# Conditioned convolution, ternary gated feed-forward, token mixing and top-two expert routing

A Trainium2 kernel in raw Bass, and a series of changes to it. Each change is traced through the code, then its result is given.

The kernel runs five hand-written engine programs plus DMAs, ordered against one another by counting semaphores, with many SBUF buffers placed over one another at fixed offsets. TensorE computes a convolution in eight groups of 128 columns, expands ternary weights into tables, runs a gated feed-forward over two halves of the tokens, and forms the token mixing, gate logits and slot positions. ScalarE and VectorE evacuate the PSUM banks, and GpSimd makes the low part `y0lo` of the hi/lo split of the convolution output. In the expert phase, SP loads weights and records into rings of four, GpSimd gathers rows of `y_tab` and scatters weighted results into `picked`, and overflow chunks run in a second loop whose trip count is read from `todo`. VectorE finally adds the two picked rows of each token to `acc`, which SP stores.

## The inputs

The reference program's inputs, by name, type and shape:

~~~text
x: float32 [32, 32, 512]
cond_128: float32 [32, 128]
fside_S_0: float32 [32]
L0_cond_weight: float32 [32, 8, 9]
L0_cond_c_weight: float32 [32, 128]
L0_ffn_w_gate: float32 [8, 170, 64]
L0_ffn_w_up: float32 [8, 170, 64]
L0_ffn_w_down: float32 [8, 64, 170]
L1_cond_W0: float32 [128, 128]
L1_cond_b0: float32 [128]
L1_cond_W1: float32 [128, 128]
L1_cond_b1: float32 [128]
L1_cond_W2: float32 [128, 8]
L1_cond_b2: float32 [8]
L1_cond_weight: float32 [8, 32, 32, 1]
L1_cond_bias_k: float32 [8, 32]
L1_ffn_gate_w: float32 [32, 512]
L1_ffn_expert_w: float32 [32, 512, 512]
L1_ffn_expert_b: float32 [32, 512]
~~~

## The kernel

This version passes the check below.

~~~python
import concourse.bass as bass
from concourse import mybir
from contextlib import ExitStack
F32 = mybir.dt.float32
F32R = mybir.dt.float32r
BF16 = mybir.dt.bfloat16
I32 = mybir.dt.int32
U32 = mybir.dt.uint32
ALU = mybir.AluOpType
ACT = mybir.ActivationFunctionType
AX = mybir.AxisListType
P = 128
NB, CH, D = 32, 32, 512
TOK = NB * CH
NT = TOK // P
NPT = P // CH
R = D // P
TAPS = 9
QW = P + 2
OCT = 8
IN8, HID8, OUT8 = D // OCT, 170, D // OCT
OB = P // OCT
HC = -(-HID8 // OB)
HALF = TOK // 2
TPH = NT // 2
BW = HC * IN8
KC = 8
E = 32
DC = D // P
U = 4
G0 = E // U
CHUNKS = TOK // P
XMAX = 16
PADROW = 1 << 20
C_ID, C_IO, C_MK, C_TRI, C_THR, C_ONE = 0, 128, 160, 164, 196, 204
CF_W = C_ONE + P
B_UP, B_ONE = 0, P
CB_W = 2 * P
def build_adaln_ffn(nc, a):
    ctx = ExitStack()
    with ctx:
        def dram(name, shape, dt):
            return nc.dram_tensor(name, shape, dt, kind="Internal").ap()
        y_tab = dram("y_tab", (TOK, D), F32)
        slots = dram("slots", ((CHUNKS + 1) * P * E, 4), I32)
        picked = dram("picked", (2 * TOK, D), F32)
        slots_v = slots.rearrange("(c p e) w -> c p e w", p=P, e=E)
        cur = [-(-nc.sbuf_base // 32) * 32]
        def region(size):
            at = cur[0]
            cur[0] += -(-size // 32) * 32
            assert cur[0] <= nc.sbuf_usable_end, (cur[0], nc.sbuf_usable_end)
            return at
        def put(name, shape, dt, at):
            return nc.alloc_sbuf_tensor_at(name, shape, dt, offset=at)
        def own(name, shape, dt):
            n = 4 if dt != BF16 else 2
            for s in shape[1:]:
                n *= s
            return put(name, shape, dt, region(n))
        class Cursor:
            def __init__(self, at, size):
                self.at, self.end = at, at + size
            def put(self, name, shape, dt):
                n = 4 if dt != BF16 else 2
                for s in shape[1:]:
                    n *= s
                t = put(name, shape, dt, self.at)
                self.at += -(-n // 32) * 32
                assert self.at <= self.end, name
                return t
        MB = R * HC * P * 4
        YB = R * TOK * 4
        r_m = region(2 * MB)
        mg = put("mg", [P, R, HC, P], F32R, r_m)
        mu = put("mu", [P, R, HC, P], F32R, r_m + MB)
        r_y = region(2 * YB)
        y0hi = put("y0hi", [P, R, TOK], F32R, r_y)
        y0lo = put("y0lo", [P, R, TOK], F32R, r_y + YB)
        md = own("md", [P, HC, D], F32R)
        r_h = region(2 * HC * HALF * 4)
        hhi = put("hhi", [P, HC, HALF], F32R, r_h)
        hlo = put("hlo", [P, HC, HALF], F32R, r_h + HC * HALF * 4)
        acc = own("acc", [P, NT, D], F32)
        r_w = region((U - 1) * DC * D * 4)
        r_t = region(4 * D * 4)
        stmp = put("stmp", [P, 2, D], F32, r_t)
        htmp = put("htmp", [P, 2, D], F32, r_t + 2 * D * 4)
        r_yr = region(2 * D * 4)
        yv = put("yv", [P, 2, D], F32, r_yr)
        yT = own("yT", [P, DC, P], F32)
        su = Cursor(r_h, 2 * HC * HALF * 4)
        xp = su.put("xp", [P, NB, QW], F32)
        base = su.put("base", [P, 3, BW], F32)
        wc = su.put("wc", [P, 3, P], F32)
        cb = su.put("cb", [P, NB, CH], F32)
        diag = su.put("diag", [NB, NB, CH], F32)
        sel = su.put("sel", [NB, NT, P], F32)
        perm = su.put("perm", [P, OCT, P], BF16)
        wrep = su.put("wrep", [P, CH, KC], F32)
        prod = su.put("prod", [P, CH, KC], F32)
        w0s = su.put("w0s", [P, P], F32)
        w1s = su.put("w1s", [P, P], F32)
        cond, h1, h2 = (su.put(n, [P, NB], F32) for n in ("cond", "h1", "h2"))
        cwt, aggt = (su.put(n, [P, CH], F32) for n in ("cwt", "aggt"))
        w2s, bkr = (su.put(n, [P, KC], F32) for n in ("w2s", "bkr"))
        tern = put("tern", [P, 3, BW], BF16, r_t)
        low = put("low", [P, BW], F32, r_t + 3 * BW * 2)
        convt = put("convt", [P, 2, R, P], F32, r_yr)
        ex = Cursor(r_m, 2 * MB)
        wring = [put(f"wring{i}", [P, DC, D], F32, r_w + i * DC * D * 4) for i in range(U - 1)]
        wring.append(ex.put("wring_last", [P, DC, D], F32))
        yg = [ex.put(f"yg{i}", [P, D], F32) for i in range(U)]
        xT = [ex.put(f"xT{i}", [P, DC, P], F32) for i in range(2)]
        res = [ex.put(f"res{i}", [P, D], F32) for i in range(U)]
        fin = put("fin", [P, 2, NT, D], F32, r_y)
        cf = own("cf", [P, CF_W], F32)
        cbf = own("cbf", [P, CB_W], BF16)
        eb = own("eb", [E, D], F32)
        bd = own("bd", [P, NT, P], F32)
        gwt = own("gwt", [P, DC, E], F32)
        rec = own("rec", [P, NT, 2, 4], I32)
        rect = [own(f"rect{i}", [P, 4], I32) for i in range(U)]
        amat = own("amat", [P, NT, E], BF16)
        b01 = own("b01", [P, 2], F32)
        rows = own("rows", [1, CH + KC], F32)
        att = own("att", [NB, KC], F32)
        sm = own("sm", [NB, 4], F32)
        attx = own("attx", [P, NT, KC], F32)
        aggb = own("aggb", [P, NT], F32)
        asum = own("asum", [P, 3], F32)
        wsc = own("wsc", [P, 3], F32)
        thr = own("thr", [P, 3], F32)
        nthr = own("nthr", [P, 3], F32)
        sud = own("sud", [P, 1], F32)
        lg = own("lg", [P, E], F32)
        mx = own("mx", [P, 8], F32)
        ix = own("ix", [P, 8], U32)
        ixf = own("ixf", [P, 2], F32)
        oh = own("oh", [P, 2, E], F32)
        gap = own("gap", [P, 1], F32)
        th = own("th", [P, 1], F32)
        comb = own("comb", [P, E], F32)
        junk = own("junk", [P, E], F32)
        sidf = own("sidf", [P, 2], F32)
        sid = own("sid", [P, NT, 2], I32)
        combT = own("combT", [E, P], F32)
        cnt = own("cnt", [E, 1], F32)
        more = own("more", [E, 1], F32)
        incl = own("incl", [E, 1], F32)
        before = own("before", [E, XMAX], F32)
        lst = own("lst", [1, 2 * XMAX + 1 + XMAX], F32)
        todo = own("todo", [1, 2 * XMAX + 1], I32)
        bank = [ctx.enter_context(nc.psum_tensor(f"bank{i}", [P, 512], F32)) for i in range(8)]
        CONV = bank[0:2]
        CBB = bank[2:4]
        PG, PU = bank[2:4], bank[5:7]
        PD = (bank[4], bank[7])
        G, UU, DN = bank[0:2], bank[2:4], bank[5:7]
        BY, BT = bank[4], bank[7]
        XT, RS = bank[0:2], bank[2:4]
        def sem(name):
            return ctx.enter_context(nc.semaphore(name))
        consts_in, conds_in, base_in, rest_in = (sem(s) for s in ("consts_in", "conds_in", "base_in", "rest_in"))
        xp_in = [sem(f"xp_in{g}") for g in range(NT)]
        acc_in = sem("acc_in")
        pads_in = sem("pads_in")
        w_in = [sem(f"w_in{u}") for u in range(U)]
        dve_chain, act_chain = sem("dve_chain"), sem("act_chain")
        ctx_mm, diag_done, cb_mm, cb_done = (sem(s) for s in ("ctx_mm", "diag_done", "cb_mm", "cb_done"))
        h1_mm, h1_done, h2_mm, h2_done = (sem(s) for s in ("h1_mm", "h1_done", "h2_mm", "h2_done"))
        att_mm, att_max, att_exp, att_done = (sem(s) for s in ("att_mm", "att_max", "att_exp", "att_done"))
        attx_mm, attx_done, bd_done = (sem(s) for s in ("attx_mm", "attx_done", "bd_done"))
        asum_done, scale_mm, tern_done = (sem(s) for s in ("asum_done", "scale_mm", "tern_done"))
        pg_mm, pg_done, pu_mm, pu_done, pd_mm, pd_done = (sem(s) for s in ("pg_mm", "pg_done", "pu_mm", "pu_done", "pd_mm", "pd_done"))
        conv_mm, convt_done, y0hi_done, y0lo_done = (sem(s) for s in ("conv_mm", "convt_done", "y0hi_done", "y0lo_done"))
        g_mm, u_mm, silu_done, h_done, hhi_done, hlo_done = (sem(s) for s in ("g_mm", "u_mm", "silu_done", "h_done", "hhi_done", "hlo_done"))
        d_mm, acc_done = sem("d_mm"), sem("acc_done")
        y_mm, y_done, yt_mm, yt_done, lg_mm = (sem(s) for s in ("y_mm", "y_done", "yt_mm", "yt_done", "lg_mm"))
        y_stored = [sem(f"y_stored{i}") for i in range(2)]
        gap_done, th_done, choice_done, pos_mm, slots_done, combt_done, eb_mm, acc2_done = (
            sem(s) for s in ("gap_done", "th_done", "choice_done", "pos_mm", "slots_done", "combt_done", "eb_mm", "acc2_done"))
        recs_out = sem("recs_out")
        cnt_mm, more_done, incl_mm, before_done, list_mm, todo_done = (
            sem(s) for s in ("cnt_mm", "more_done", "incl_mm", "before_done", "list_mm", "todo_done"))
        rec_in = [sem(f"rec_in{u}") for u in range(U)]
        yg_in = [sem(f"yg_in{u}") for u in range(U)]
        res_out = [sem(f"res_out{u}") for u in range(U)]
        yg_zero, pool_steps = sem("yg_zero"), sem("pool_steps")
        xt_mm, xt_done, r_mm, res_done = (sem(s) for s in ("xt_mm", "xt_done", "r_mm", "res_done"))
        fin_in = [sem(f"fin_in{j}") for j in range(NT)]
        out_done, out_stored = sem("out_done"), sem("out_stored")
        ident = cf[:, C_ID:C_ID + P]
        iota = cf[:, C_IO:C_IO + E]
        bmask = cf[:, C_MK:C_MK + NPT]
        ones = cf[:, C_ONE:C_ONE + P]
        NCONST, NCOND, NREST = 5, 11, 5
        block = ctx.enter_context(nc.Block())
        def down_parts(g):
            return () if g < 2 else (g - 2,) if g < NT - 1 else range(NT - 3, OCT)
        @block.sync
        def _(sp):
            sp.dma_start(cond[:], a["condT"]).then_inc(conds_in, 16)
            sp.dma_start(cwt[:], a["cwT"]).then_inc(conds_in, 16)
            sp.dma_start(rows[:], a["rows"]).then_inc(conds_in, 16)
            sp.dma_start(cf[:], a["cf"]).then_inc(consts_in, 16)
            sp.dma_start(xp[:, 0:NPT], a["xp"][:, 0:NPT]).then_inc(xp_in[0], 16)
            sp.dma_start(base[:], a["base"]).then_inc(base_in, 16)
            for g in range(1, NT):
                sp.dma_start(xp[:, NPT * g:NPT * (g + 1)], a["xp"][:, NPT * g:NPT * (g + 1)]).then_inc(xp_in[g], 16)
            sp.dma_start(acc[:], a["x"].rearrange("(j p) d -> p j d", p=P)).then_inc(acc_in, 16)
            sp.dma_start(slots.rearrange("(p n) w -> p (n w)", p=P), a["pads"].to_broadcast([P, a["pads"].shape[1]])).then_inc(pads_in, 16)
            def load_w(i, e, u):
                sp.dma_start(wring[u][:], a["w"][bass.ds(e, 1)].rearrange("a p c d -> p (a c) d")).then_inc(w_in[u], 16)
            for u in range(U - 1):
                load_w(u, u, u)
            def store_y(j):
                sp.wait_ge(y_done, j + 1)
                sp.dma_start(y_tab[P * j:P * (j + 1)], yv[:, j % 2]).then_inc(y_stored[j % 2], 16)
            for j in range(TPH):
                store_y(j)
            sp.wait_ge(u_mm, 2 * HC)
            sp.wait_ge(g_mm, 2 * HC)
            load_w(U - 1, U - 1, U - 1)
            for j in range(TPH, NT):
                store_y(j)
            def load_rec(chunk, e, u):
                sp.dma_start(rect[u][:], slots_v[bass.ds(chunk, 1), :, bass.ds(e, 1), :].rearrange("c p e w -> (c p) (e w)")).then_inc(rec_in[u], 16)
            sp.wait_ge(recs_out, 2 * NT * 16)
            for u in range(U):
                load_rec(0, u, u)
            with sp.Fori(1, G0) as g:
                for u in range(U):
                    sp.wait_ge(r_mm, g * U + (u - U + 1))
                    load_w(g * U + u, g * U + u, u)
                    sp.wait_ge(res_out[u], g * 16)
                    load_rec(0, g * U + u, u)
            sp.wait_ge(todo_done, 1)
            bodies = sp.value_load(todo[0:1, 2 * XMAX:2 * XMAX + 1], min_val=0, max_val=XMAX // U)
            with sp.If(bodies > 0):
                with sp.Fori(G0, bodies + G0) as g:
                    for u in range(U):
                        e = sp.value_load(todo[0:1, bass.ds(g * U + (u - E), 1)], min_val=0, max_val=E - 1)
                        c = sp.value_load(todo[0:1, bass.ds(g * U + (u - E + XMAX), 1)], min_val=0, max_val=CHUNKS)
                        sp.wait_ge(r_mm, g * U + (u - U + 1))
                        load_w(None, e, u)
                        sp.wait_ge(res_out[u], g * 16)
                        load_rec(c, e, u)
            for u in range(U):
                sp.wait_ge(res_out[u], (bodies + G0) * 16)
                sp.nop()
            for j in range(NT):
                for k in range(2):
                    sp.dma_start(fin[:, k, j], picked[(k * NT + j) * P:(k * NT + j + 1) * P]).then_inc(fin_in[j], 16)
            for j in range(NT):
                sp.wait_ge(out_done, j + 1)
                sp.dma_start(a["out"][P * j:P * (j + 1)], acc[:, j]).then_inc(out_stored, 16)
            sp.wait_ge(out_stored, NT * 16)
        @block.gpsimd
        def _(pool):
            for g in range(NT):
                pool.wait_ge(y0hi_done, g + 1)
                nc.gpsimd.tensor_tensor(y0lo[:, :, P * g:P * (g + 1)], convt[:, g % 2], y0hi[:, :, P * g:P * (g + 1)].bitcast(F32), ALU.subtract).then_inc(y0lo_done, 1)
            pool.wait_ge(pads_in, 16)
            pool.wait_ge(rest_in, NREST * 16)
            for j in range(NT):
                pool.wait_ge(slots_done, j + 1)
                for k in range(2):
                    pool.indirect_dma_start(out=slots, out_offset=bass.IndirectOffsetOnAxis(ap=sid[:, j, k:k + 1], axis=0),
                                            in_=rec[:, j, k], in_offset=None).then_inc(recs_out, 16)
            pool.wait_ge(g_mm, 2 * HC)
            pool.wait_ge(u_mm, 2 * HC)
            for u in range(U):
                nc.gpsimd.memset(yg[u][:], 0.0).then_inc(yg_zero, 1)
            pool.wait_ge(yg_zero, U)
            for i in range(2):
                pool.wait_ge(y_stored[i], NT // 2 * 16)
            last_token, last_row = pool.to_reg(TOK - 1), pool.to_reg(2 * TOK - 1)
            def gather(g, u, first=False):
                pool.wait_ge(rec_in[u], (g + 1) * 16)
                if not first:
                    pool.wait_ge(xt_mm, g * U + (u - U + 1))
                pool.sem_inc(pool_steps, 1)
                pool.indirect_dma_start(out=yg[u][:], out_offset=None, in_=y_tab,
                                        in_offset=bass.IndirectOffsetOnAxis(ap=rect[u][:, 0:1].bitcast(U32), axis=0),
                                        bounds_check=last_token, oob_is_err=False).then_inc(yg_in[u], 16)
            def scatter(i, u):
                pool.wait_ge(res_done, i + 1)
                pool.sem_inc(pool_steps, 1)
                pool.indirect_dma_start(out=picked, out_offset=bass.IndirectOffsetOnAxis(ap=rect[u][:, 1:2].bitcast(U32), axis=0),
                                        in_=res[u][:], in_offset=None,
                                        bounds_check=last_row, oob_is_err=False).then_inc(res_out[u], 16)
            LAG = 2
            for u in range(U):
                gather(0, u, True)
                if u >= LAG:
                    scatter(u - LAG, u - LAG)
            def body(g):
                for u in range(U):
                    gather(g, u)
                    scatter(g * U + (u - LAG), (u - LAG) % U)
            with pool.Fori(1, G0) as g:
                body(g)
            pool.wait_ge(todo_done, 1)
            bodies = pool.value_load(todo[0:1, 2 * XMAX:2 * XMAX + 1], min_val=0, max_val=XMAX // U)
            with pool.If(bodies > 0):
                with pool.Fori(G0, bodies + G0) as g:
                    body(g)
            for t in range(LAG):
                scatter((bodies + G0) * U + (t - LAG), U - LAG + t)
        @block.scalar
        def _(act):
            chain = [0]
            def link(ins):
                chain[0] += 1
                ins.then_inc(act_chain, 1)
                act.wait_ge(act_chain, chain[0])
            for t, k in ((b01, "b01"), (w0s, "w0"), (w1s, "w1"), (w2s, "w2"), (sel, "sel"), (wrep, "wrep"), (bkr, "bkr"), (gwt, "gwT")):
                act.dma_start(t[:], a[k]).then_inc(conds_in, 16)
            for t, k in ((perm, "perm"), (wc, "wc"), (cbf, "cb"), (eb, "eb")):
                act.dma_start(t[:], a[k]).then_inc(consts_in, 16)
            act.dma_start(rec[:], a["rec"]).then_inc(rest_in, 16 * NREST)
            for hm, bcol, h, hd in ((h1_mm, 0, h1, h1_done), (h2_mm, 1, h2, h2_done)):
                act.wait_ge(hm, 1)
                nc.scalar.activation(h[:], BY[:, NB * bcol:NB * (bcol + 1)], ACT.Gelu, bias=b01[:, bcol:bcol + 1]).then_inc(hd, 1)
                if bcol == 0:
                    act.wait_ge(base_in, 16)
                    for m in range(3):
                        if m:
                            act.wait_ge(asum_done, m)
                        nc.scalar.activation(low[:], base[:, m], ACT.Abs, accum_out=asum[:, m:m + 1]).then_inc(asum_done, 1)
                    act.wait_ge(cb_mm, 1)
                    for h_ in range(2):
                        nc.scalar.activation(cb[:].rearrange("p n c -> p (n c)")[:, 512 * h_:512 * (h_ + 1)], CBB[h_][:], ACT.Copy).then_inc(cb_done, 1)
            act.wait_ge(att_max, 1)
            nc.scalar.activation(att[:], BY[0:NB, 64:64 + KC], ACT.Exp, bias=sm[:, 1:2], accum_out=sm[:, 2:3]).then_inc(att_exp, 1)
            def conv_hi(g):
                act.wait_ge(convt_done, g + 1)
                nc.scalar.activation(y0hi[:, :, P * g:P * (g + 1)], convt[:, g % 2], ACT.Copy).then_inc(y0hi_done, 1)
            def gate_table(k):
                act.wait_ge(pg_mm, k + 1)
                for h_ in range(2):
                    v = nc.scalar.activation(mg[:, 2 * h_:2 * h_ + 2, :, OB * k:OB * (k + 1)],
                                             PG[h_][:, 0:BW // 2].rearrange("p (r c o) -> p r c o", r=2, o=OB), ACT.Copy)
                v.then_inc(pg_done, 1)
            def down_table(k):
                act.wait_ge(pd_mm, k + 1)
                for h_, (c0, c1) in enumerate(((0, 6), (6, HC))):
                    v = nc.scalar.activation(md[:, c0:c1, OUT8 * k:OUT8 * (k + 1)],
                                             PD[h_][:, 0:(c1 - c0) * OUT8].rearrange("p (c o) -> p c o", o=OUT8), ACT.Copy)
                v.then_inc(pd_done, 1)
            for g in range(NT):
                conv_hi(g)
                gate_table(g)
                for k in down_parts(g):
                    down_table(k)
                if g == 1:
                    act.wait_ge(attx_mm, 1)
                    nc.scalar.activation(attx[:].rearrange("p g k -> p (g k)"), BT[:, 64:64 + NT * KC], ACT.Copy).then_inc(attx_done, 1)
            def silu(n):
                act.wait_ge(g_mm, n + 1)
                if n >= 2:
                    act.wait_ge(h_done, n - 1)
                nc.scalar.activation(stmp[:, n % 2], G[n % 2][:], ACT.Silu, scale=wsc[:, 0:1]).then_inc(silu_done, 1)
            def hid_hi(n):
                act.wait_ge(h_done, n + 1)
                nc.scalar.activation(hhi[:, n % HC], htmp[:, n % 2], ACT.Copy).then_inc(hhi_done, 1)
            def y_evac(j):
                act.wait_ge(y_mm, j + 1)
                if j == 0:
                    act.wait_ge(y0lo_done, NT)
                if j >= 2:
                    act.wait_ge(y_stored[j % 2], j // 2 * 16)
                    act.wait_ge(yt_mm, j - 1)
                nc.scalar.activation(yv[:, j % 2], BY[:], ACT.Identity, bias=aggb[:, j:j + 1]).then_inc(y_done, 1)
            def yt_evac(j):
                act.wait_ge(yt_mm, j + 1)
                if j >= 1:
                    act.wait_ge(lg_mm, j)
                nc.scalar.activation(yT[:].rearrange("p c t -> p (c t)"), BT[:], ACT.Copy).then_inc(yt_done, 1)
            def weight_tanh(j):
                act.wait_ge(gap_done, j + 1)
                nc.scalar.activation(th[:], gap[:], ACT.Tanh, scale=0.5).then_inc(th_done, 1)
            act.wait_ge(tern_done, 3)
            for half in range(2):
                for c in range(HC):
                    n = half * HC + c
                    silu(n)
                    if c >= 1:
                        hid_hi(n - 1)
                    if half == 1:
                        j = TPH - 1
                        if c == 0:
                            y_evac(j)
                        if c == 1:
                            yt_evac(j)
                        if c == 3:
                            weight_tanh(j)
                hid_hi(half * HC + HC - 1)
                for t in range(1, TPH + half):
                    j = half * TPH + t - 1
                    y_evac(j)
                    yt_evac(j)
                    weight_tanh(j)
            def evac(i, g, u, first=False):
                act.wait_ge(r_mm, i + 1)
                if not first:
                    act.wait_ge(res_out[u], g * 16)
                nc.scalar.activation(res[u][:], RS[u % 2][:], ACT.Copy, scale=rect[u][:, 2:3].bitcast(F32)).then_inc(res_done, 1)
            for u in range(U):
                act.wait_ge(rec_in[u], 16)
                evac(u, 0, u, True)
            def body(g):
                for u in range(U):
                    act.wait_ge(rec_in[u], (g + 1) * 16)
                    evac(g * U + u, g, u)
            with act.Fori(1, G0) as g:
                body(g)
            act.wait_ge(todo_done, 1)
            bodies = act.value_load(todo[0:1, 2 * XMAX:2 * XMAX + 1], min_val=0, max_val=XMAX // U)
            with act.If(bodies > 0):
                with act.Fori(G0, bodies + G0) as g:
                    body(g)
        @block.vector
        def _(dve):
            chain = [0]
            def link(ins):
                chain[0] += 1
                ins.then_inc(dve_chain, 1)
                dve.wait_ge(dve_chain, chain[0])
            dve.wait_ge(consts_in, NCONST * 16)
            dve.wait_ge(ctx_mm, 1)
            nc.vector.tensor_tensor(diag[:], BT[0:NB, 0:CH].unsqueeze(1).to_broadcast([NB, NB, CH]),
                                    ident[0:NB, 0:NB].unsqueeze(2).to_broadcast([NB, NB, CH]), ALU.mult).then_inc(diag_done, 1)
            dve.wait_ge(scale_mm, 1)
            nc.vector.tensor_scalar(wsc[:], BT[:, 32:35], 1.0 / (OCT * HID8 * IN8), None, ALU.mult).then_inc(dve_chain, 1)
            chain[0] += 1
            dve.wait_ge(dve_chain, chain[0])
            nc.vector.tensor_scalar(thr[:], wsc[:], 0.5, None, ALU.mult).then_inc(dve_chain, 1)
            nc.vector.tensor_scalar(nthr[:], wsc[:], -0.5, None, ALU.mult).then_inc(dve_chain, 1)
            nc.vector.tensor_tensor(sud[:], wsc[:, 1:2], wsc[:, 2:3], ALU.mult).then_inc(dve_chain, 1)
            chain[0] += 3
            dve.wait_ge(dve_chain, chain[0])
            def quantize(m):
                link(nc.vector.tensor_scalar(low[:], base[:, m], nthr[:, m:m + 1], None, ALU.is_lt))
                nc.vector.scalar_tensor_tensor(tern[:, m], base[:, m], thr[:, m:m + 1], low[:], ALU.is_gt, ALU.subtract).then_inc(tern_done, 1)
                dve.wait_ge(tern_done, m + 1)
            def conv_evac(g):
                dve.wait_ge(conv_mm, g + 1)
                if g == 0:
                    dve.wait_ge(cb_done, 2)
                if g >= 2:
                    dve.wait_ge(y0hi_done, g - 1)
                    dve.wait_ge(y0lo_done, g - 1)
                nc.vector.tensor_tensor(convt[:, g % 2].rearrange("p r (n c) -> p r n c", c=CH),
                                        CONV[g % 2][:].rearrange("p (n r c) -> p r n c", n=NPT, c=CH),
                                        cb[:, NPT * g:NPT * (g + 1)].unsqueeze(1).to_broadcast([P, R, NPT, CH]), ALU.add).then_inc(convt_done, 1)
            def up_table(k):
                dve.wait_ge(pu_mm, k + 1)
                for h_ in range(2):
                    v = nc.vector.tensor_copy(mu[:, 2 * h_:2 * h_ + 2, :, OB * k:OB * (k + 1)],
                                              PU[h_][:, 0:BW // 2].rearrange("p (r c o) -> p r c o", r=2, o=OB))
                v.then_inc(pu_done, 1)
            quantize(0)
            quantize(1)
            for g in range(NT):
                conv_evac(g)
                up_table(g)
                if g == 0:
                    quantize(2)
                    dve.wait_ge(att_mm, 1)
                    link(nc.vector.reduce_max(sm[:, 0:1], BY[0:NB, 64:64 + KC], axis=AX.X))
                    nc.vector.tensor_scalar(sm[:, 1:2], sm[:, 0:1], -1.0, None, ALU.mult).then_inc(att_max, 1)
                    dve.wait_ge(att_exp, 1)
                    link(nc.vector.reciprocal(sm[:, 3:4], sm[:, 2:3]))
                    nc.vector.tensor_scalar(att[:], att[:], sm[:, 3:4], None, ALU.mult).then_inc(att_done, 1)
                if g == 1:
                    dve.wait_ge(attx_done, 1)
                    link(nc.vector.tensor_tensor(prod[:, 0:NT, :], attx[:], bkr[:].unsqueeze(1).to_broadcast([P, NT, KC]), ALU.mult))
                    link(nc.vector.tensor_reduce(aggb[:], prod[:, 0:NT, :], AX.X, ALU.add))
                if g >= 1:
                    for t in ((g - 1, NT - 1) if g == NT - 1 else (g - 1,)):
                        link(nc.vector.tensor_tensor(prod[:], wrep[:], attx[:, t].unsqueeze(1).to_broadcast([P, CH, KC]), ALU.mult))
                        link(nc.vector.tensor_reduce(aggt[:], prod[:], AX.X, ALU.add))
                        link(nc.vector.tensor_tensor(bd[:, t].rearrange("p (b o) -> p b o", b=NPT),
                                                     aggt[:].unsqueeze(1).to_broadcast([P, NPT, CH]),
                                                     bmask.unsqueeze(2).to_broadcast([P, NPT, CH]), ALU.mult))
            def hidden(n):
                dve.wait_ge(silu_done, n + 1)
                dve.wait_ge(u_mm, n + 1)
                if n >= 2:
                    dve.wait_ge(hhi_done, n - 1)
                    dve.wait_ge(hlo_done, n - 1)
                nc.vector.tensor_tensor(htmp[:, n % 2], UU[n % 2][:], stmp[:, n % 2], ALU.mult).then_inc(h_done, 1)
            def hid_lo(n):
                dve.wait_ge(hhi_done, n + 1)
                nc.vector.tensor_tensor(hlo[:, n % HC], htmp[:, n % 2], hhi[:, n % HC].bitcast(F32), ALU.subtract).then_inc(hlo_done, 1)
            def acc_evac(j):
                if j == 0:
                    dve.wait_ge(acc_in, 16)
                dve.wait_ge(d_mm, j + 1)
                nc.vector.scalar_tensor_tensor(acc[:, j], DN[j % 2][:], sud[:, 0:1], acc[:, j], ALU.mult, ALU.add).then_inc(acc_done, 1)
            def choose(j):
                dve.wait_ge(lg_mm, j + 1)
                link(nc.vector.tensor_copy(lg[:], BY[:, 0:E]))
                link(nc.vector.max(mx[:], lg[:]))
                nc.vector.tensor_tensor(gap[:], mx[:, 0:1], mx[:, 1:2], ALU.subtract).then_inc(gap_done, 1)
                link(nc.vector.max_index(ix[:], mx[:], lg[:]))
                link(nc.vector.tensor_copy(ixf[:], ix[:, 0:2]))
                for k in range(2):
                    link(nc.vector.tensor_scalar(oh[:, k], iota, ixf[:, k:k + 1], None, ALU.is_equal))
                link(nc.vector.tensor_tensor(amat[:, j], oh[:, 0], oh[:, 1], ALU.add))
            def weigh(j):
                dve.wait_ge(th_done, j + 1)
                for k, s in ((0, 0.5), (1, -0.5)):
                    link(nc.vector.tensor_scalar(rec[:, j, k, 2:3].bitcast(F32), th[:], s, 0.5, ALU.mult, ALU.add))
                link(nc.vector.tensor_scalar(comb[:], oh[:, 0], rec[:, j, 0, 2:3].bitcast(F32), None, ALU.mult))
                nc.vector.scalar_tensor_tensor(comb[:], oh[:, 1], rec[:, j, 1, 2:3].bitcast(F32), comb[:], ALU.mult, ALU.add).then_inc(choice_done, 1)
            def place(j):
                dve.wait_ge(pos_mm, j + 1)
                nc.vector.tensor_copy(combT[:], BY[0:E, 64:64 + P]).then_inc(combt_done, 1)
                link(nc.vector.scalar_tensor_tensor(lg[:], BY[:, E:2 * E], float(E), iota, ALU.mult, ALU.add))
                for k in range(2):
                    link(nc.vector.scalar_tensor_tensor(junk[:], iota, ixf[:, k:k + 1], lg[:], ALU.is_equal, ALU.mult, accum_out=sidf[:, k:k + 1]))
                nc.vector.tensor_copy(sid[:, j], sidf[:]).then_inc(slots_done, 1)
                dve.wait_ge(slots_done, j + 1)
            def add_bias(j):
                dve.wait_ge(eb_mm, j + 1)
                nc.vector.tensor_tensor(acc[:, j], acc[:, j], BT[:], ALU.add).then_inc(acc2_done, 1)
            dve.wait_ge(rest_in, NREST * 16)
            for half in range(2):
                for c in range(HC):
                    n = half * HC + c
                    hidden(n)
                    if c >= 1:
                        hid_lo(n - 1)
                    if half == 1:
                        j = TPH - 1
                        if c == 2:
                            choose(j)
                        if c == 3:
                            weigh(j)
                        if c == 4:
                            place(j)
                        if c == 5:
                            add_bias(j)
                hid_lo(half * HC + HC - 1)
                acc_evac(half * TPH)
                for t in range(1, TPH + half):
                    j = half * TPH + t - 1
                    choose(j)
                    weigh(j)
                    place(j)
                    add_bias(j)
                    if t < TPH:
                        acc_evac(j + 1)
            def xt_evac(i, u, first=False):
                dve.wait_ge(xt_mm, i + 1)
                if not first:
                    dve.wait_ge(r_mm, i - 1)
                nc.vector.tensor_copy(xT[u % 2][:].rearrange("p c t -> p (c t)"), XT[u % 2][:]).then_inc(xt_done, 1)
            xt_evac(0, 0, True)
            xt_evac(1, 1, True)
            dve.wait_ge(cnt_mm, 1)
            link(nc.vector.tensor_copy(cnt[:], BY[0:E, 0:1]))
            nc.vector.tensor_scalar(junk[0:E, 0:8], cf[0:E, C_THR:C_THR + 8], cnt[:, 0:1], 0.0, ALU.is_lt, ALU.add, accum_out=more[:]).then_inc(more_done, 1)
            dve.wait_ge(incl_mm, 1)
            link(nc.vector.tensor_copy(incl[:], BY[0:E, 0:1]))
            nc.vector.tensor_scalar(before[:], iota[0:E, 0:XMAX], incl[:, 0:1], None, ALU.is_ge).then_inc(before_done, 1)
            dve.wait_ge(list_mm, 1)
            ends = lst[:, 2 * XMAX + 1:]
            link(nc.vector.tensor_copy(lst[:, 0:2 * XMAX + 1], BY[0:1, 0:2 * XMAX + 1]))
            link(nc.vector.tensor_scalar(ends, lst[:, 0:XMAX], float(E), None, ALU.is_ge))
            link(nc.vector.tensor_tensor(lst[:, 0:XMAX], lst[:, 0:XMAX], ends, ALU.subtract))
            link(nc.vector.scalar_tensor_tensor(lst[:, XMAX:2 * XMAX], iota[0:1, 0:XMAX], 1.0, lst[:, XMAX:2 * XMAX], ALU.add, ALU.subtract))
            link(nc.vector.scalar_tensor_tensor(junk[0:1, 0:XMAX], ends, float(CHUNKS), lst[:, XMAX:2 * XMAX], ALU.mult, ALU.max))
            link(nc.vector.tensor_copy(lst[:, XMAX:2 * XMAX], junk[0:1, 0:XMAX]))
            link(nc.vector.tensor_scalar(junk[0:1, 0:XMAX // U], cf[0:1, C_IO:C_IO + XMAX:U], lst[:, 2 * XMAX:2 * XMAX + 1], 0.0, ALU.is_lt, ALU.add,
                                         accum_out=lg[0:1, 0:1]))
            nc.vector.tensor_copy(todo[:, 2 * XMAX:2 * XMAX + 1], lg[0:1, 0:1]).then_inc(dve_chain, 1)
            chain[0] += 1
            link(nc.vector.tensor_copy(todo[:, 0:2 * XMAX], lst[:, 0:2 * XMAX]))
            nc.vector.engine_nop().then_inc(todo_done, 1)
            for u in range(2, U):
                xt_evac(u, u)
            def body(g):
                for u in range(U):
                    xt_evac(g * U + u, u)
            with dve.Fori(1, G0) as g:
                body(g)
            bodies = dve.value_load(todo[0:1, 2 * XMAX:2 * XMAX + 1], min_val=0, max_val=XMAX // U)
            with dve.If(bodies > 0):
                with dve.Fori(G0, bodies + G0) as g:
                    body(g)
            for j in range(NT):
                dve.wait_ge(fin_in[j], 32)
                link(nc.vector.tensor_tensor(acc[:, j], acc[:, j], fin[:, 0, j], ALU.add))
                nc.vector.tensor_tensor(acc[:, j], acc[:, j], fin[:, 1, j], ALU.add).then_inc(out_done, 1)
        @block.tensor
        def _(pe):
            mm = nc.tensor.matmul
            pe.wait_ge(conds_in, NCOND * 16)
            pe.wait_ge(consts_in, NCONST * 16)
            mm(BT[0:NB, 0:CH], cond[:], cwt[:], start=True, stop=False)
            mm(BT[0:NB, 0:CH], ones[0:1, 0:NB], rows[:, 0:CH], start=False, stop=True).then_inc(ctx_mm, 1)
            mm(BY[:, 0:NB], w0s[:], cond[:], start=True, stop=True).then_inc(h1_mm, 1)
            pe.wait_ge(diag_done, 1)
            for h_ in range(2):
                v = mm(CBB[h_][:], ones[0:NB, :], diag[:].rearrange("b n c -> b (n c)")[:, 512 * h_:512 * (h_ + 1)], start=True, stop=True)
            v.then_inc(cb_mm, 1)
            def conv(g):
                pe.wait_ge(xp_in[g], 16)
                if g >= 2:
                    pe.wait_ge(convt_done, g - 1)
                for b in range(NPT):
                    for s in range(3):
                        v = mm(CONV[g % 2][:, P * b:P * (b + 1)], xp[:, NPT * g + b, s:s + P], wc[:, s], start=(s == 0), stop=(s == 2))
                v.then_inc(conv_mm, 1)
            def table(k, m, banks, made, used):
                if k >= 1:
                    pe.wait_ge(used, k)
                cut = BW // 2 if m < 2 else 6 * OUT8
                for h_, (c0, c1) in enumerate(((0, cut), (cut, BW))):
                    v = mm(banks[h_][:, 0:c1 - c0], perm[:, k], tern[:, m, c0:c1], start=True, stop=True)
                v.then_inc(made, 1)
            pe.wait_ge(asum_done, 3)
            mm(BT[:, 32:35], ones, asum[:], start=True, stop=True).then_inc(scale_mm, 1)
            pe.wait_ge(h1_done, 1)
            mm(BY[:, NB:2 * NB], w1s[:], h1[:], start=True, stop=True).then_inc(h2_mm, 1)
            conv(0)
            pe.wait_ge(h2_done, 1)
            mm(BY[0:NB, 64:64 + KC], h2[:], w2s[:], start=True, stop=False)
            mm(BY[0:NB, 64:64 + KC], ones[0:1, 0:NB], rows[:, CH:CH + KC], start=False, stop=True).then_inc(att_mm, 1)
            pe.wait_ge(cb_done, 2)
            for g in range(NT):
                if g >= 1:
                    conv(g)
                if g == 0:
                    pe.wait_ge(tern_done, 2)
                table(g, 0, PG, pg_mm, pg_done)
                table(g, 1, PU, pu_mm, pu_done)
                if g == 1:
                    pe.wait_ge(att_done, 1)
                    for t in range(NT):
                        v = mm(BT[:, 64 + KC * t:64 + KC * (t + 1)], sel[:, t], att[:], start=True, stop=True)
                    v.then_inc(attx_mm, 1)
                if g == 2:
                    pe.wait_ge(attx_done, 1)
                    pe.wait_ge(tern_done, 3)
                for k in down_parts(g):
                    table(k, 2, PD, pd_mm, pd_done)
            pe.wait_ge(pg_done, OCT)
            pe.wait_ge(pu_done, OCT)
            def hidden(n, half):
                c = n % HC
                if n % HC == 0:
                    pe.wait_ge(y0hi_done, (half + 1) * TPH)
                    pe.wait_ge(y0lo_done, (half + 1) * TPH)
                for banks, tab, used, made in ((G, mg, silu_done, g_mm), (UU, mu, h_done, u_mm)):
                    if n >= 2:
                        pe.wait_ge(used, n - 1)
                    for r in range(R):
                        for part, y in enumerate((y0hi, y0lo)):
                            v = mm(banks[n % 2][:], tab[:, r, c], y[:, r, HALF * half:HALF * (half + 1)],
                                   start=(r == 0 and part == 0), stop=(r == R - 1 and part == 1))
                    v.then_inc(made, 1)
            def layer2_y(j):
                pe.wait_ge(acc_done, j + 1)
                if j >= 1:
                    pe.wait_ge(slots_done, j)
                mm(BY[:], bd[:, j], acc[:, j], start=True, stop=True).then_inc(y_mm, 1)
            def layer2_yt(j):
                pe.wait_ge(y_done, j + 1)
                if j >= 1:
                    pe.wait_ge(acc2_done, j)
                for c in range(DC):
                    v = nc.tensor.transpose(BT[:, P * c:P * (c + 1)], yv[:, j % 2, P * c:P * (c + 1)], ident)
                v.then_inc(yt_mm, 1)
            def layer2_logits(j):
                pe.wait_ge(yt_done, j + 1)
                for c in range(DC):
                    v = mm(BY[:, 0:E], yT[:, c], gwt[:, c], start=(c == 0), stop=(c == DC - 1))
                v.then_inc(lg_mm, 1)
            def layer2_positions(j):
                pe.wait_ge(choice_done, j + 1)
                for t in range(j):
                    mm(BY[:, E:2 * E], cbf[:, B_ONE:B_ONE + P], amat[:, t], start=(t == 0), stop=False)
                mm(BY[:, E:2 * E], cbf[:, B_UP:B_UP + P], amat[:, j], start=(j == 0), stop=True)
                nc.tensor.transpose(BY[0:E, 64:64 + P], comb[:], ident).then_inc(pos_mm, 1)
            def layer2_bias(j):
                pe.wait_ge(combt_done, j + 1)
                mm(BT[:], combT[:], eb[:], start=True, stop=True).then_inc(eb_mm, 1)
            layer2 = (layer2_y, layer2_yt, layer2_logits, layer2_positions, layer2_bias)
            def down(j, steps):
                half, t = divmod(j, TPH)
                if j >= 2:
                    pe.wait_ge(acc_done, j - 1)
                for c in range(HC):
                    if t == 0:
                        pe.wait_ge(hhi_done, half * HC + c + 1)
                        pe.wait_ge(hlo_done, half * HC + c + 1)
                    for part, h in enumerate((hhi, hlo)):
                        v = mm(DN[j % 2][:], h[:, c, P * t:P * (t + 1)], md[:, c], start=(c == 0 and part == 0), stop=(c == HC - 1 and part == 1))
                    if steps and c % 2 == 1:
                        layer2[c // 2](j - 1)
                v.then_inc(d_mm, 1)
            for half in range(2):
                for c in range(HC):
                    hidden(half * HC + c, half)
                    if half == 1 and c < len(layer2):
                        layer2[c](TPH - 1)
                pe.wait_ge(pd_done, OCT)
                for t in range(TPH):
                    down(half * TPH + t, t >= 1)
            for step in layer2:
                step(NT - 1)
            def transposes(g, u, i, first=False):
                pe.wait_ge(yg_in[u], (g + 1) * 16)
                if not first:
                    pe.wait_ge(xt_done, i - 1)
                for c in range(DC):
                    v = nc.tensor.transpose(XT[u % 2][:, P * c:P * (c + 1)], yg[u][:, P * c:P * (c + 1)], ident)
                v.then_inc(xt_mm, 1)
            def product(g, u, i, first=False):
                pe.wait_ge(xt_done, i + 1)
                pe.wait_ge(w_in[u], (g + 1) * 16)
                if not first:
                    pe.wait_ge(res_done, i - 1)
                for c in range(DC):
                    v = mm(RS[u % 2][:], xT[u % 2][:, c], wring[u][:, c], start=(c == 0), stop=(c == DC - 1))
                v.then_inc(r_mm, 1)
            transposes(0, 0, 0, True)
            for j in range(NT):
                v = mm(BY[0:E, 0:1], amat[:, j], cbf[:, B_ONE:B_ONE + 1], start=(j == 0), stop=(j == NT - 1))
            v.then_inc(cnt_mm, 1)
            transposes(0, 1, 1, True)
            product(0, 0, 0, True)
            pe.wait_ge(more_done, 1)
            mm(BY[0:E, 0:1], cf[0:E, C_TRI:C_TRI + E], more[:], start=True, stop=True).then_inc(incl_mm, 1)
            pe.wait_ge(before_done, 1)
            mm(BY[0:1, 0:XMAX], ones[0:E, 0:1], before[:], start=True, stop=True)
            mm(BY[0:1, XMAX:2 * XMAX], more[:], before[:], start=True, stop=True)
            mm(BY[0:1, 2 * XMAX:2 * XMAX + 1], more[:], ones[0:E, 0:1], start=True, stop=True).then_inc(list_mm, 1)
            for u in range(2, U):
                transposes(0, u, u)
                product(0, u - 1, u - 1, u - 1 < 2)
            def body(g):
                for u in range(U):
                    transposes(g, u, g * U + u)
                    if u == 0:
                        product(g - 1, U - 1, g * U - 1)
                    else:
                        product(g, u - 1, g * U + (u - 1))
            with pe.Fori(1, G0) as g:
                body(g)
            pe.wait_ge(todo_done, 1)
            bodies = pe.value_load(todo[0:1, 2 * XMAX:2 * XMAX + 1], min_val=0, max_val=XMAX // U)
            with pe.If(bodies > 0):
                with pe.Fori(G0, bodies + G0) as g:
                    body(g)
            product(bodies + (G0 - 1), U - 1, (bodies + G0) * U - 1)
def layouts(i):
    import numpy as np
    f = np.float32
    x = i["x"]
    out = {}
    xp = np.zeros((R, CH, NB, QW), f)
    xp[:, :, :, 1:1 + P] = x.reshape(NB, CH, P, R).transpose(3, 1, 0, 2)
    out["xp"] = xp.reshape(P, NB, QW)
    out["x"] = x.reshape(TOK, D)
    cw = i["L0_cond_weight"]
    per = CH // 4
    wc = np.zeros((R, CH, 3, R, CH), f)
    for s in range(R):
        for d in range(3):
            for r in range(R):
                tap = 4 * (d - 1) + s - r + 4
                if 0 <= tap < TAPS:
                    for co in range(CH):
                        g0 = co // per * per
                        wc[s, g0:g0 + per, d, r, co] = cw[co, :, tap]
    out["wc"] = wc.reshape(P, 3, P)
    def hidden_pad(w, axis):
        shape = list(w.shape)
        shape[axis] = HC * OB
        p = np.zeros(shape, f)
        p[tuple(slice(0, n) for n in w.shape)] = w
        return p
    base = np.zeros((P, 3, BW), f)
    for m, k in enumerate(("L0_ffn_w_gate", "L0_ffn_w_up")):
        w = hidden_pad(i[k], 1).reshape(OCT, HC * OB, OB, R)
        base[:, m] = w.transpose(0, 2, 3, 1).reshape(P, BW)
    w = hidden_pad(i["L0_ffn_w_down"], 2).reshape(OCT, OUT8, HC, OB)
    base[:, 2] = w.transpose(0, 3, 2, 1).reshape(P, BW)
    out["base"] = base
    out["condT"] = i["cond_128"].T
    out["cwT"] = i["L0_cond_c_weight"].T
    out["rows"] = np.concatenate([i["fside_S_0"], i["L1_cond_b2"]])[None]
    out["b01"] = np.stack([i["L1_cond_b0"], i["L1_cond_b1"]], 1)
    out["w0"], out["w1"], out["w2"] = i["L1_cond_W0"], i["L1_cond_W1"], i["L1_cond_W2"]
    out["wrep"] = np.tile(i["L1_cond_weight"][..., 0].transpose(2, 1, 0), (NPT, 1, 1))
    out["bkr"] = np.tile(i["L1_cond_bias_k"].T, (NPT, 1))
    out["gwT"] = i["L1_ffn_gate_w"].T.reshape(DC, P, E).transpose(1, 0, 2)
    out["w"] = i["L1_ffn_expert_w"].reshape(E, D, DC, P).transpose(0, 3, 2, 1)
    out["eb"] = i["L1_ffn_expert_b"]
    sel = np.zeros((NB, NT, P), f)
    for b in range(NB):
        sel[b, b // NPT, b % NPT * CH:(b % NPT + 1) * CH] = 1
    out["sel"] = sel
    S = np.zeros((OCT, OCT, OCT), f)
    S[0, 0, 0] = 1
    for n in range(1, OCT):
        S[0, n, n] = S[n, 0, n] = 1
        S[n, n, 0] = -1
    for t in ((1, 2, 3), (1, 4, 5), (1, 7, 6), (2, 4, 6), (2, 5, 7), (3, 4, 7), (3, 6, 5)):
        for v in range(3):
            p_, q_, r_ = t[v], t[(v + 1) % 3], t[(v + 2) % 3]
            S[p_, q_, r_], S[q_, p_, r_] = 1, -1
    perm = np.zeros((OCT, OB, OCT, OCT, OB), f)
    for j in range(OCT):
        for n in range(OCT):
            for k in range(OCT):
                for d in range(OB):
                    perm[j, d, k, n, d] = S[j, n, k]
    import ml_dtypes
    out["perm"] = perm.reshape(P, OCT, P).astype(ml_dtypes.bfloat16)
    cf = np.zeros((P, CF_W), f)
    cf[:, C_ID:C_ID + P] = np.eye(P)
    cf[:, C_IO:C_IO + E] = np.arange(E)
    cf[:, C_MK:C_MK + NPT] = np.arange(P)[:, None] // CH == np.arange(NPT)
    cf[0:E, C_TRI:C_TRI + E] = np.triu(np.ones((E, E)))
    cf[:, C_THR:C_THR + 8] = np.append(np.arange(1, CHUNKS) * P, 2 * TOK)
    cf[:, C_ONE:C_ONE + P] = 1
    out["cf"] = cf
    cb = np.ones((P, CB_W), f)
    cb[:, B_UP:B_UP + P] = np.triu(np.ones((P, P)), 1)
    out["cb"] = cb.astype(ml_dtypes.bfloat16)
    rec = np.zeros((P, NT, 2, 4), np.int32)
    tok = np.arange(TOK).reshape(NT, P).T
    rec[:, :, :, 0] = tok[:, :, None]
    rec[:, :, :, 1] = tok[:, :, None] + np.array([0, TOK])
    out["rec"] = rec
    pads = np.zeros(((CHUNKS + 1) * E, 4), np.int32)
    pads[:, 0:2] = PADROW
    out["pads"] = pads.reshape(1, -1)
    return {k: np.ascontiguousarray(v) for k, v in out.items()}
def kernel(**inputs):
    import numpy as np
    import concourse.bacc as bacc
    from concourse.bass_utils import run_bass_kernel_spmd
    arrays = layouts({k: np.asarray(v) for k, v in inputs.items()})
    nc = bacc.Bacc("TRN2", target_bir_lowering=False, num_devices=1)
    a = {k: nc.dram_tensor(f"in_{k}", v.shape, mybir.dt.from_np(v.dtype), kind="ExternalInput").ap() for k, v in arrays.items()}
    a["out"] = nc.dram_tensor("out", (TOK, D), F32, kind="ExternalOutput").ap()
    build_adaln_ffn(nc, a)
    r = run_bass_kernel_spmd(nc, [{f"in_{k}": v for k, v in arrays.items()}], core_ids=[0])
    return r.results[0]["out"].reshape(NB, CH, D)
~~~

## The check

Each version is built for the chip and then run in the instruction-level simulator with its race detector on. The run must end, and the outputs must be finite and agree with the reference within bounds. A version can fail by a data race (a PSUM bank conflict among them), a semaphore race, a deadlock, NaN or inf, wrong values, a read of memory that it has not written, or a refusal by the build. The simulator fills memory that was never written with NaN and refuses most reads of bytes that still belong to an earlier tile.

## Change 1, to the kernel above

~~~diff
--- before.py
+++ after.py
@@ -280,16 +280,14 @@
                 pool.wait_ge(rec_in[u], (g + 1) * 16)
                 if not first:
                     pool.wait_ge(xt_mm, g * U + (u - U + 1))
-                pool.sem_inc(pool_steps, 1)
                 pool.indirect_dma_start(out=yg[u][:], out_offset=None, in_=y_tab,
                                         in_offset=bass.IndirectOffsetOnAxis(ap=rect[u][:, 0:1].bitcast(U32), axis=0),
-                                        bounds_check=last_token, oob_is_err=False).then_inc(yg_in[u], 16)
+                                        bounds_check=TOK - 1, oob_is_err=False).then_inc(yg_in[u], 16)
             def scatter(i, u):
                 pool.wait_ge(res_done, i + 1)
-                pool.sem_inc(pool_steps, 1)
                 pool.indirect_dma_start(out=picked, out_offset=bass.IndirectOffsetOnAxis(ap=rect[u][:, 1:2].bitcast(U32), axis=0),
                                         in_=res[u][:], in_offset=None,
-                                        bounds_check=last_row, oob_is_err=False).then_inc(res_out[u], 16)
+                                        bounds_check=2 * TOK - 1, oob_is_err=False).then_inc(res_out[u], 16)
             LAG = 2
             for u in range(U):
                 gather(0, u, True)
~~~

The change removes the `pool.sem_inc(pool_steps, 1)` before each indirect DMA in `gather` and `scatter`, and passes `bounds_check` as integers instead of the registers `last_token` and `last_row`. Two things are to be checked: whether the waits on `rec_in[u]`, `xt_mm` and `res_done` still hold back the indirect DMAs, and whether the integer bounds skip the `PADROW` rows in every loop pass.

`gather` has `pool.wait_ge(rec_in[u], (g + 1) * 16)` in front of its DMA and, after the first four calls, `pool.wait_ge(xt_mm, g * U + (u - U + 1))`. `scatter` has `pool.wait_ge(res_done, i + 1)`. The Trainium skill, "DMA: Bandwidth & Descriptors", states that a wait is taken on the issuing sequencer before the DMA is dispatched. Each gather therefore finds `rect[u]` loaded and, from step 4 on, the transposes of step i - 4, the last readers of `yg[u]`, finished; each scatter finds `res[u]` written. No `wait_ge` names `pool_steps`, so its increments held back nothing.

`TOK` is 1024, so the bounds are 1023 and 2047, the numbers that `pool.to_reg` receives. They do not depend on `g`, so the first four steps, the passes 1 to 7 and the overflow passes all use the same limits. `PADROW` is 1048576, above both, and `oob_is_err=False` makes such a row a skip. Real records carry tokens 0 to 1023 and rows 0 to 2047, so none is dropped, and a skipped row of `yg[u]` keeps the memset's zero or an earlier token's finite data.

Verdict: it passes the check.

Result: the version passed the check.

## Change 2, to the kernel above

~~~diff
--- before.py
+++ after.py
@@ -803,6 +803,8 @@
     out["gwT"] = i["L1_ffn_gate_w"].T.reshape(DC, P, E).transpose(1, 0, 2)
     out["w"] = i["L1_ffn_expert_w"].reshape(E, D, DC, P).transpose(0, 3, 2, 1)
     out["eb"] = i["L1_ffn_expert_b"]
+    def bf16_bits(v):
+        return (np.ascontiguousarray(v).view(np.uint32) >> 16).astype(np.uint16)
     sel = np.zeros((NB, NT, P), f)
     for b in range(NB):
         sel[b, b // NPT, b % NPT * CH:(b % NPT + 1) * CH] = 1
@@ -822,8 +824,7 @@
             for k in range(OCT):
                 for d in range(OB):
                     perm[j, d, k, n, d] = S[j, n, k]
-    import ml_dtypes
-    out["perm"] = perm.reshape(P, OCT, P).astype(ml_dtypes.bfloat16)
+    out["perm"] = bf16_bits(perm.reshape(P, OCT, P))
     cf = np.zeros((P, CF_W), f)
     cf[:, C_ID:C_ID + P] = np.eye(P)
     cf[:, C_IO:C_IO + E] = np.arange(E)
@@ -834,7 +835,7 @@
     out["cf"] = cf
     cb = np.ones((P, CB_W), f)
     cb[:, B_UP:B_UP + P] = np.triu(np.ones((P, P)), 1)
-    out["cb"] = cb.astype(ml_dtypes.bfloat16)
+    out["cb"] = bf16_bits(cb)
     rec = np.zeros((P, NT, 2, 4), np.int32)
     tok = np.arange(TOK).reshape(NT, P).T
     rec[:, :, :, 0] = tok[:, :, None]
~~~

The change builds `perm` and `cb` on the host as `uint16` arrays holding the upper halves of the float32 words, instead of `ml_dtypes.bfloat16` arrays. Two things are to be checked: whether every value in `perm` and `cb` is exact in its upper 16 bits, and whether the inputs declared from those arrays reach the BF16 tiles `perm` and `cbf` through `act.dma_start` with their bits unchanged.

`perm` holds only the entries 0, 1 and -1 of `S`, and `cb` holds only 0 and 1. As float32 words these are 0x00000000, 0x3F800000 and 0xBF800000, whose lower 16 bits are zero. The shift by 16 in `bf16_bits` therefore drops nothing, and the upper halves are the bf16 patterns.

`kernel` declares each input with `mybir.dt.from_np(v.dtype)`, so `in_perm` and `in_cb` become uint16 tensors. The tiles are `su.put("perm", [P, OCT, P], BF16)` and `own("cbf", [P, CB_W], BF16)`. The transfer is `act.dma_start(t[:], a[k])`, and neither side is bitcast. Equal width does not make the dtypes equal: a source and a destination of different dtypes are a cast. The Trainium skill, "DMA: Bandwidth & Descriptors", states that a cast during DMA belongs to the GpSimd path alone and that this is enforced when the kernel is built.

ScalarE's loop over `(perm, "perm"), (wc, "wc"), (cbf, "cb"), (eb, "eb")` reaches `perm` first, so the build stops at that DMA; `cbf` carries the same mismatch two entries later.

Verdict: the build refuses it.

Result: the version was refused by the build.

~~~text
ValueError: only gpsimd can initiate dmas that cast (dtypes that differ, or float32r to float32r), but attempted to cast in_=AP(tensor=DRamTensorHandle(name='in_perm', shape=VecI64([128, 8, 128]), dtype=dt.uint16, base_partition=0, manual_sbuf_range=None, manual_base_name=None, donated_from=None), offset=0, ap=[[1024, 128], [128, 8], [1, 128]], const_val=None, runtime_checks=(), dep_tracking_offset=None) to out=AP(tensor=SBTensorHandle(name='perm_67', shape=VecI64([128, 8, 128]), dtype=dt.bfloat16, base_partition=0, manual_sbuf_range=(155776, 157824), manual_base_name='perm', donated_from=None), offset=0, ap=[[1024, 128], [128, 8], [1, 128]], const_val=None, runtime_checks=(), dep_tracking_offset=None)
  line 856, in kernel: build_adaln_ffn(nc, a)
  line 311, in build_adaln_ffn: @block.scalar
[cut]
~~~

## Change 3, on top of change 1

~~~diff
--- before.py
+++ after.py
@@ -186,7 +186,7 @@
         rec_in = [sem(f"rec_in{u}") for u in range(U)]
         yg_in = [sem(f"yg_in{u}") for u in range(U)]
         res_out = [sem(f"res_out{u}") for u in range(U)]
-        yg_zero, pool_steps = sem("yg_zero"), sem("pool_steps")
+        yg_zero = sem("yg_zero")
         xt_mm, xt_done, r_mm, res_done = (sem(s) for s in ("xt_mm", "xt_done", "r_mm", "res_done"))
         fin_in = [sem(f"fin_in{j}") for j in range(NT)]
         out_done, out_stored = sem("out_done"), sem("out_stored")
@@ -275,7 +275,6 @@
             pool.wait_ge(yg_zero, U)
             for i in range(2):
                 pool.wait_ge(y_stored[i], NT // 2 * 16)
-            last_token, last_row = pool.to_reg(TOK - 1), pool.to_reg(2 * TOK - 1)
             def gather(g, u, first=False):
                 pool.wait_ge(rec_in[u], (g + 1) * 16)
                 if not first:
@@ -365,8 +364,6 @@
                 nc.scalar.activation(hhi[:, n % HC], htmp[:, n % 2], ACT.Copy).then_inc(hhi_done, 1)
             def y_evac(j):
                 act.wait_ge(y_mm, j + 1)
-                if j == 0:
-                    act.wait_ge(y0lo_done, NT)
                 if j >= 2:
                     act.wait_ge(y_stored[j % 2], j // 2 * 16)
                     act.wait_ge(yt_mm, j - 1)
~~~

The change deletes `pool_steps`, the registers `last_token` and `last_row`, and the wait on `y0lo_done` for `NT` in `y_evac(0)`. Two things are to be checked: whether the GpSimd reads of `convt` that make `y0lo` are all ordered before `y_evac` writes `yv` at the same address, and whether no remaining code uses `pool_steps`, `last_token` or `last_row`.

`convt` and `yv` are both put at `r_yr`, each as two halves of 512 fp32, so `yv[:, 0]` is the same bytes as `convt[:, 0]`. GpSimd makes `y0lo` in eight subtracts that read `convt[:, g % 2]`; the subtract of group 6 is the last to read half 0. `y_evac(0)` writes `yv[:, 0]` after `act.wait_ge(y_mm, j + 1)` alone.

Behind `y_mm` at 1 stand `acc_done` at 1 and `d_mm` at 1. On that path TensorE's first half waits for `y0lo_done` at 4, and VectorE's `conv_evac(7)` waits for `g - 1`, which is 6. That covers groups 0 to 5. The wait for 8 belongs to the second half of `hidden`, which TensorE issues after `down(1)`, where `layer2_y(0)` stands. No line makes ScalarE wait for a seventh count before `y_evac(0)`, so it can overwrite `convt[:, 0]` while group 6 is still being read.

The names are clean: `gather` and `scatter` of the version it starts from pass `TOK - 1` and `2 * TOK - 1`, and `pool_steps` stands only in its declaration. The unordered write of `yv` over `convt` is a data race.

Verdict: it fails with a data race.

Result: the version failed with a data race.

~~~text
RaceCondition: Single-core race (core 0)
WRITE(yv_59) without proper synchronization with prior op READ(convt_81) which is Pool instruction #12, but this WRITE is only synchronized with Pool instructions through #11.
Prior Instruction I-530 :  PL TensorTensor wait:S[y0hi_done]>=7 out=[dt.float32r@y0lo_52_set+768:[[4096, 128], [1024, 4], [1, 128]]] in=[dt.float32@convt_81_set:[[1024, 128], [1, 512]], dt.float32@y0hi_51_set+768:[[4096, 128], [1024, 4], [1, 128]]] op=AluOpType.subtract  update:S[y0lo_done]++1
Current Instruction I-923 : ACT Activation wait:S[y_mm]>=1 out=[dt.float32@yv_59_set:[[1024, 128], [1, 512]]] in=[dt.float32@bank4_set:[[512, 128], [1, 512]], dt.float32@aggb_113_set:[[8, 128], [1, 1]], 1, 0] func=ActivationFunctionType.Identity  update:S[y_done]++1
~~~

## Change 4, to the kernel above

~~~diff
--- before.py
+++ after.py
@@ -326,8 +326,6 @@
                 if bcol == 0:
                     act.wait_ge(base_in, 16)
                     for m in range(3):
-                        if m:
-                            act.wait_ge(asum_done, m)
                         nc.scalar.activation(low[:], base[:, m], ACT.Abs, accum_out=asum[:, m:m + 1]).then_inc(asum_done, 1)
                     act.wait_ge(cb_mm, 1)
                     for h_ in range(2):
~~~

The change removes the waits on `asum_done` between the three `ACT.Abs` activations that write `low` and accumulate into `asum`. Two things are to be checked: whether the successive ScalarE writes of the whole of `low` are ordered without a semaphore wait between them, and whether `asum_done` at 3 still means that all columns of `asum` are written before the `scale_mm` matmul reads them.

`low` is one buffer of `BW` = 11 * 64 = 704 fp32 per partition. The activations for `m` = 0, 1 and 2 each write all of `low[:]`, and each puts its sum in its own column `asum[:, m:m + 1]`. The wait on `base_in` stands in front of them, before the loop, and no wait stands inside it. The Trainium skill, "ScalarE: Activation LUTs", gives back-to-back ACTIVATEs an overlap of about 93 ns, so issue order does not finish one before the next starts. Nothing tells `m` = 1 that the write by `m` = 0 is complete: two writes of the same 704 elements stand unordered.

`asum_done` gets one increment from each activation on its completion, three in all. `pe.wait_ge(asum_done, 3)` can pass only when all three are complete, so `scale_mm` still reads finished columns.

The values left in `low` are never used, since `quantize` rewrites the whole buffer before it reads it; no result on a chip hangs on which write lands last. The check nevertheless counts the unordered writes of `low` as a data race, met at the second activation.

Verdict: it fails with a data race.

Result: the version failed with a data race.

~~~text
RaceCondition: Single-core race (core 0)
WRITE(low_80) without proper synchronization with prior op WRITE(low_80) which is Activation instruction #15, but this WRITE is only synchronized with Activation instructions through #0.
Prior Instruction I-770 : ACT Activation wait:S[base_in]>=16 out=[dt.float32@low_80_set:[[704, 128], [1, 704]], dt.float32@asum_114_set:[[3, 128], [1, 1]]] in=[dt.float32@base_62_set:[[2112, 128], [1, 704]], 0, 1, 0] func=ActivationFunctionType.Abs  update:S[asum_done]++1
Current Instruction I-771 : ACT Activation out=[dt.float32@low_80_set:[[704, 128], [1, 704]], dt.float32@asum_114_set+1:[[3, 128], [1, 1]]] in=[dt.float32@base_62_set+704:[[2112, 128], [1, 704]], 0, 1, 0] func=ActivationFunctionType.Abs  update:S[asum_done]++1
~~~
